# A change to a kernel

A Trainium2 kernel in raw Bass. Each change is traced through the code before it is run; then its result is given, and at the end why.

## The inputs

The reference program's inputs, by name, type and shape:

~~~text
L0_attn_x: float32 [16, 512, 256]
L0_attn_Wr: float32 [256, 256]
L0_attn_Wk: float32 [256, 256]
L0_attn_Wv: float32 [256, 256]
L0_attn_Wo: float32 [256, 256]
L0_attn_W1: float32 [1024, 256]
L0_attn_b1: float32 [1024]
L0_attn_W2: float32 [256, 1024]
L0_attn_b2: float32 [256]
L0_attn_ln1_g: float32 [256]
L0_attn_ln1_b: float32 [256]
L0_attn_ln2_g: float32 [256]
L0_attn_ln2_b: float32 [256]
L0_ffn_We: float32 [8, 256, 256]
L0_ffn_be: float32 [8, 256]
L0_ffn_Wg: float32 [256, 8]
L0_ffn_bg: float32 [8]
~~~

## The kernel

This version passes the check below. Parts that the changes do not touch are left out, as marked.

~~~python
import itertools
from contextlib import ExitStack
import concourse.bass as bass
from concourse import mybir
F32 = mybir.dt.float32
F32R = mybir.dt.float32r
U32 = mybir.dt.uint32
ALU = mybir.AluOpType
ACT = mybir.ActivationFunctionType
P = 128
B, T, D, F, E = 16, 512, 256, 1024, 8
STEPS = 16
N = STEPS * B
CHUNKS = T // STEPS
TILES = N // P
# ... lines 16 to 29 left out
LAG_Y = 1
LAG_S = 3
LAG_Z = 5
LAG_M = 6
LAG_F = 7
LIF_BEATS = CHUNKS + 4
FIRST_STEADY = LAG_F
LAST_FULL = CHUNKS - 1 + LAG_Y
LAST_BEAT = CHUNKS - 1 + LAG_F
FIRST_TAIL = CHUNKS + LAG_S
C_B1, C_B2, C_G1, C_BE1 = 0, FK, FK + DK, FK + 2 * DK
C_BG = C_BE1 + DK
C_IOTA = C_BG + TILES * E
C_ID = C_IOTA + E
C_G2 = C_ID + P
C_BE2 = C_G2 + D
C_BEXP = C_BE2 + TILES * D
C_ALL = C_BEXP + D
PIECE = DK * D
PIECE0 = DK * (D + E)
W1_PIECES = DK * F // PIECE
W2_PIECES = FK * D // PIECE
PIECES = W1_PIECES + W2_PIECES + E
RAW_SLOTS = 6
WARM = 5
BRIDGE = 14
BRIDGE_ATTN, BRIDGE_T, BRIDGE_W1 = 46, 4, 8
BRIDGE_Y = 12
TERM_SLOTS = E - 2
ROW_HH, ROW_LH, ROW_HL = 0, 32, 64
STACK = ROW_HL + E
STEADY = dict(y=(0, 1, 2, 3, 4), y_low=5, z_sum=5, spikes_h1=(), fin_sum=5,
              gate=(6, 7, 8, 9, 10, 11, 12, 13, 14, 15, 17, 19), add_e0=(18, 22),
              ln1_sum=8, ln1_stats=(9, 9), ln1_aggr=10, ln1_norm=12, x1_low=19,
# ... lines 64 to 83 stand in the diff
        self.k = k
    @property
    def edge(self):
        return self.k < FIRST_STEADY or self.k > LAST_FULL
    @property
    def split_y(self):
        return self.k >= FIRST_STEADY and self.has(LAG_RKV)
    @property
    def late(self):
        return self.k > LAST_FULL
    @property
    def ahead(self):
        return self.late and Beat(self.k - 1).late and self.has(LAG_S)
    @property
    def tail(self):
        return self.k >= FIRST_TAIL
    @property
    def last_m(self):
        return self.k == LAST_BEAT - LAG_F + LAG_M
    @property
    def early(self):
        return self.k < FIRST_STEADY
    @property
    def dve_spikes(self):
        return FK if self.edge else 0
    def value(self, per, lag, add=0):
        return per * (self.k - lag) + add
    def has(self, lag):
        return 0 <= self.k - lag < CHUNKS + (lag == LAG_X)
    def lif(self):
        return 0 <= self.k < LIF_BEATS
    def chunk(self, lag):
        return self.value(1, lag)
    def slot(self, lag, slots):
        return (self.k - lag) % slots
    def fills(self, add=0):
        done = lambda lag: min(max(self.k - lag, 0), CHUNKS)
        return 3 * done(LAG_RKV) + 4 * done(LAG_Y) + done(LAG_S) + add
    def w2_fills(self):
        return self.fills(-4 if Beat(self.k - 1).has(LAG_Y) else 0)
    def loads(self, lag, slots):
        return 16 * ((self.k - lag) // slots + 1)
def some(n):
    return n > 0
def build(nc, x_T, x_tok, w_rkv, w_o, w_1, w_2, w_e0, w_e, consts, out):
    with ExitStack() as ctx:
        def sb(name, shape, dt=F32):
            return ctx.enter_context(nc.sbuf_tensor(name, shape, dt))
        def sem(name):
            return ctx.enter_context(nc.semaphore(name))
# ... lines 134 to 151 left out
        xa = sb("xa", [P, TILES, D])
# ... lines 153 to 156 left out
        x1n = sb("x1n", [P, TILES, D])
# ... lines 158 to 166 left out
        odd_sum = sb("odd_sum", [P, 2, TILES, D])
        acc = sb("acc", [P, 2, TILES, D])
        res = sb("res", [P, TILES, D])
# ... lines 170 to 175 left out
        chosen = sb("chosen", [P, TILES, 2, E])
        gate = sb("gate", [P, 2, TILES, E])
        gate_parts = sb("gate_parts", [P, TILES, STACK], F32R)
        gate_T = sb("gate_T", [STACK, TILES, P], F32R)
        stats = [sb(f"stats{i}", [P, TILES, 6]) for i in range(4)]
        mv = [sb(f"mv{i}", [P, TILES, 2]) for i in range(4)]
        veps = [sb(f"veps{i}", [P, TILES]) for i in range(4)]
        shift = [sb(f"shift{i}", [P, TILES]) for i in range(4)]
        rstd = [sb(f"rstd{i}", [P, TILES]) for i in range(4)]
        ps_proj = ctx.enter_context(nc.psum_tensor("ps_proj", [P, 2, 2, N], F32))
        ps_attn = ctx.enter_context(nc.psum_tensor("ps_attn", [P, 2, 256], F32))
        ps_zx = ctx.enter_context(nc.psum_tensor("ps_zx", [P, 2, 256], F32))
        ps_e0 = ctx.enter_context(nc.psum_tensor("ps_e0", [P, TILES, 512], F32))
        ps_e = ctx.enter_context(nc.psum_tensor("ps_e", [P, 2, TILES, D], F32))
        consts_loaded = sem("consts_loaded")
        wrkv_loaded = [sem(f"wrkv_loaded{f}") for f in range(3)]
        wrkv_hi_ready, wrkv_lo_ready = sem("wrkv_hi_ready"), sem("wrkv_lo_ready")
        x_hi_ready, x_lo_ready = sem("x_hi_ready"), sem("x_lo_ready")
        xt_lowered = sem("xt_lowered")
        bias_hi_ready, bias_lo_ready = sem("bias_hi_ready"), sem("bias_lo_ready")
        wo_loaded, wo_hi_ready, wo_lo_ready = sem("wo_loaded"), sem("wo_hi_ready"), sem("wo_lo_ready")
        y_hi_ready, y_lo_ready = sem("y_hi_ready"), sem("y_lo_ready")
        raw_loaded = [sem(f"raw_loaded{i}") for i in range(RAW_SLOTS)]
        split_hi, w1_low_ready, low_written = sem("split_hi"), sem("w1_low_ready"), sem("low_written")
        raw_lowered = [sem(f"raw_lowered{i}") for i in range(RAW_SLOTS)]
        xt_loaded = [sem("xt_loaded0"), sem("xt_loaded1")]
        xa_loaded, xb_loaded = sem("xa_loaded"), sem("xb_loaded")
        out_stored = sem("out_stored")
        vec_set, pool_set = sem("vec_set"), sem("pool_set")
        proj_filled, proj_read = sem("proj_filled"), sem("proj_read")
        lif = sem("lif")
        state_steps = sem("state_steps")
        y_steps, attn_done, ln1_steps = sem("y_steps"), sem("attn_done"), sem("ln1_steps")
        x1n_ready, x1T_done, x1_ready = sem("x1n_ready"), sem("x1T_done"), sem("x1_ready")
        x1_hi_ready, x1_lo_ready = sem("x1_hi_ready"), sem("x1_lo_ready")
        s1_ready = sem("s1_ready")
        z_ready, zT_done, xb_ready = sem("z_ready"), sem("zT_done"), sem("xb_ready")
        ln2_steps, ln3_steps = sem("ln2_steps"), sem("ln3_steps")
        x3T_done, x3_hi_ready, x3_lo_ready = sem("x3T_done"), sem("x3_hi_ready"), sem("x3_lo_ready")
        rstd_ready = [sem(f"rstd_ready{i}") for i in range(4)]
        e0_done, expert_done = sem("e0_done"), sem("expert_done")
        gate_steps, gexp_ready = sem("gate_steps"), sem("gexp_ready")
        gateT_done, gateT_ready, bias_done = sem("gateT_done"), sem("gateT_ready"), sem("bias_done")
        e0_added, term_ready = sem("e0_added"), sem("term_ready")
        first_added, last_added, second_added = sem("first_added"), sem("last_added"), sem("second_added")
        even_added, odd_added = sem("even_added"), sem("odd_added")
        fin_steps, x3_ready, res_ready = sem("fin_steps"), sem("x3_ready"), sem("res_ready")
        Y_STEPS, LN1_STEPS, LN2_STEPS, LN3_STEPS, GATE_STEPS, FIN_STEPS = 2, 6, 8, 5, 15, 7
        ADDED = 16 * (E // 2 - 1)
        GATES_DONE = 13
        def experts_of(fill):
            if fill == E - 2:
                return (E - 1,), range(TILES)
            first = 1 + 2 * (fill // TILES)
            return (first, first + 1), (fill % TILES,)
# ... lines 231 to 233 left out
            if p < W1_PIECES:
                s = slice(p * PIECE, (p + 1) * PIECE)
                return w_1[:, s], w1_hi[:, s], w1_lo[:, s], PIECE
            p -= W1_PIECES
            if p < W2_PIECES:
                s = slice(p * PIECE, (p + 1) * PIECE)
                return w_2[:, s], w2_hi[:, s], w2_lo[:, s], PIECE
            p -= W2_PIECES
            if p == 0:
                return w_e0, we0_hi[:, :], we0_lo[:, :], PIECE0
            return w_e[p - 1], we_hi[:, p - 1, :], we_lo[:, p - 1, :], PIECE
        def pieces_in(k):
            per = {-2: range(0, 4), -1: range(4, 6), 0: range(6, 9), 1: range(9, 12), 2: range(12, 15), 3: range(15, 16)}
            return per.get(k, range(0))
        def negated(p):
            return p >= W1_PIECES
        def lowered_in(k):
            return [p for p in pieces_in(k - 1) if negated(p)]
        def bias_bank(k):
            return ps_attn if Beat(k).late else ps_zx
        def expert_bank(b, fill):
            if not b.tail:
                return ps_e[:, (b.slot(LAG_M, 2) * (E - 1) + fill) % 2]
            i = ((E - 1) * (b.k - FIRST_TAIL) + fill) % 4
# ... lines 258 to 264 stand in the diff
        block = ctx.enter_context(nc.Block())
        @block.sync
        def _(sp):
            def load_xt(b):
                if some(b.value(1, LAG_X + 1)):
                    sp.wait_ge(x_lo_ready, b.value(1, LAG_X + 1))
                s = b.slot(LAG_X, 2)
                sp.dma_start(xt[:, s], x_T[b.chunk(LAG_X)]).then_inc(xt_loaded[s], 16)
            def beat(b):
                if b.has(LAG_X) and b.k != LAG_X + 1:
                    load_xt(b)
                if b.k == LAG_X:
                    for f in range(3):
                        sp.dma_start(wrkv_raw[:, f, :], w_rkv[f]).then_inc(wrkv_loaded[f], 16)
                for p in pieces_in(b.k):
                    src, _, _, n = pieces_of(p)
                    if p >= RAW_SLOTS and not negated(p - RAW_SLOTS):
                        sp.wait_ge(w1_low_ready, p - RAW_SLOTS + 1)
                    if p >= RAW_SLOTS and negated(p - RAW_SLOTS):
                        sp.wait_ge(low_written, p - RAW_SLOTS - W1_PIECES + 1)
                    sp.dma_start(term[:, p % RAW_SLOTS, 0:n], src).then_inc(raw_loaded[p % RAW_SLOTS], 16)
                if b.k == LAG_X:
                    load_xt(Beat(LAG_X + 1))
                    sp.dma_start(cst[:], consts).then_inc(consts_loaded, 16)
                    sp.dma_start(wo[:], w_o).then_inc(wo_loaded, 16)
                if b.has(LAG_Y - 1):
                    if some(b.value(LN1_STEPS, LAG_Y, 1)):
                        sp.wait_ge(ln1_steps, b.value(LN1_STEPS, LAG_Y, 1))
                    sp.dma_start(xa[:], x_tok[b.chunk(LAG_Y - 1)]).then_inc(xa_loaded, 16)
                if b.has(LAG_Z - 1):
                    if some(b.value(LN2_STEPS, LAG_Z, LN2_STEPS)):
# ... lines 296 to 300 left out
        def _(pe):
# ... lines 302 to 309 left out
            def proj_bank(b, fill):
                if some(b.fills(fill - 1)):
# ... lines 312 to 327 left out
            def attn(b):
                pe.wait_ge(y_steps, b.value(Y_STEPS, LAG_Y, Y_STEPS))
                if some(b.value(DK, LAG_Y)):
                    pe.wait_ge(x1_ready, b.value(DK, LAG_Y))
                if some(b.value(1, LAG_M)):
# ... lines 333 to 353 left out
            def x1_T(b):
                pe.wait_ge(x1n_ready, b.value(1, LAG_Y, 1))
                transpose4(ps_attn, lambda k, j: x1n[:, j, k * P:(k + 1) * P], x1T_done)
# ... lines 357 to 359 left out
            def w2(b, fill):
                bank = proj_bank(b, fill)
                pe.wait_ge(s1_ready, b.value(FK, LAG_S, FK))
# ... lines 363 to 393 left out
            def expert0(b):
                pe.wait_ge(x3_lo_ready, b.value(1, LAG_M, 1))
                if some(b.value(2, LAG_M)):
# ... lines 397 to 402 left out
            def expert(b, fill):
                if b.tail and (b.k > FIRST_TAIL or fill > 1):
                    if b.k == FIRST_TAIL and fill < 4:
                        pe.wait_ge(proj_read, b.fills())
                    elif b.last_m and fill == E - 2:
# ... lines 408 to 410 left out
                elif some(b.value(E - 1, LAG_M, fill - 1)):
# ... lines 412 to 420 left out
            def gates_T(b):
                pe.wait_ge(gate_steps, b.value(GATE_STEPS, LAG_M, GATE_STEPS))
                if Beat(b.k - 1).late:
                    pe.wait_ge(fin_steps, b.value(FIN_STEPS, LAG_F, 1))
# ... lines 425 to 436 left out
            def z_T(b):
                pe.wait_ge(z_ready, b.value(2, LAG_Z, 2))
                if Beat(b.k - 1).late:
                    pe.wait_ge(x3_lo_ready, b.value(1, LAG_Z))
                elif b.has(LAG_F):
                    pe.wait_ge(fin_steps, b.value(FIN_STEPS, LAG_F, 1))
# ... lines 443 to 450 left out
            def tail(b):
# ... lines 452 to 466 left out
                after = Beat(b.k + 1)
# ... lines 468 to 470 left out
            def beat(b):
                edge = b.edge
                if b.tail:
                    if b.has(LAG_M):
                        tail(b)
                    return
                if b.k == LAG_S + 1:
                    pe.wait_ge(x1_ready, b.value(DK, LAG_Y))
                    bridge(ps_attn[:, 0, :], BRIDGE_Y)
                if b.has(LAG_Z) and edge and b.k < FIRST_STEADY:
                    z_T(b)
                if b.has(LAG_M) and b.k > LAG_M and not Beat(b.k - 1).late:
                    expert0(b)
                if b.has(LAG_Z) and edge and b.k > FIRST_STEADY:
                    z_T(b)
                if b.has(LAG_RKV) and not edge:
# ... lines 487 to 494 left out
                if b.has(LAG_Z) and not edge:
                    z_T(b)
                fill = 0
                if b.has(LAG_RKV):
                    for f in range(3):
                        if f == 2 or edge:
# ... lines 501 to 506 left out
                if b.has(LAG_Y) and b.early:
# ... lines 508 to 510 left out
                if b.has(LAG_S) and b.ahead:
                    for part in (0, 1):
                        expert(b, part)
                if b.has(LAG_S):
                    if b.k == LAG_S:
# ... lines 516 to 518 left out
                if b.has(LAG_M) and not b.early and not b.ahead:
                    expert(b, 0)
                if b.has(LAG_Y) and not b.early:
                    x1_T(b)
                if b.has(LAG_M) and not b.early:
                    for part in ((2,) if b.ahead else (1, 2)):
                        expert(b, part)
                if b.has(LAG_Y):
# ... lines 527 to 529 left out
                    if b.has(LAG_Z) and b.early:
                        x3_T(b)
                    w1(b, fill, (2, 3))
                if b.k == LAG_M - 1:
                    pe.wait_ge(low_written, PIECES - W1_PIECES)
                    expert0(Beat(LAG_M))
                    for part in (0, 1):
                        expert(Beat(LAG_M), part)
                if b.has(LAG_M):
                    for part in ((2, 3) if b.early else (3,)):
                        expert(b, part)
                if b.has(LAG_Z) and not b.early and not b.late:
                    x3_T(b)
                if b.has(LAG_M):
# ... lines 544 to 548 left out
                    after = Beat(b.k + 1)
                    if b.late and not after.tail:
                        expert0(after)
                    biases(b)
                    if b.late and after.tail:
# ... lines 554 to 558 left out
        def _(act):
# ... lines 560 to 576 left out
            def read_x1(b):
                slot = b.slot(LAG_Y, 4)
                if b.has(LAG_M) and not b.early:
                    read_expert(b, 0)
                act.wait_ge(x1T_done, b.value(1, LAG_Y, 1))
                if some(b.value(2, LAG_Y + 4, 2)):
                    act.wait_ge(z_ready, b.value(2, LAG_Y + 4, 2))
                if some(b.fills()):
# ... lines 585 to 590 left out
            def read_expert(b, fill):
                act.wait_ge(expert_done, b.value(E - 1, LAG_M, fill + 1))
                experts, tiles = experts_of(fill)
                bank = expert_bank(b, fill)
                for e in experts:
                    if e == 1:
                        if some(b.value(FIN_STEPS, LAG_M + 1)):
                            act.wait_ge(fin_steps, b.value(FIN_STEPS, LAG_M + 1))
                    elif some(b.value(ADDED, LAG_M + 1, 16 * (e // 2))):
                        act.wait_ge(odd_added if e % 2 else even_added, b.value(ADDED, LAG_M + 1, 16 * (e // 2)))
                if fill == 0:
                    act.wait_ge(gate_steps, b.value(GATE_STEPS, LAG_M, GATES_DONE))
                for e in experts:
                    for j in tiles:
                        dst = odd_sum[:, b.slot(LAG_M, 2), j, :] if e == 1 else term[:, e - 2, j * D:(j + 1) * D]
                        src = bank[:, e - experts[0] if len(experts) == 2 else j, :]
                        last = nc.scalar.activation(dst, src, ACT.Identity,
                                                    scale=gate[:, b.slot(LAG_M, 2), j, e:e + 1])
                last.then_inc(term_ready, 1)
# ... lines 610 to 622 left out
            def read_x3(b):
                act.wait_ge(x3T_done, b.value(1, LAG_Z, 1))
                if some(b.value(E - 1, LAG_Z + 2, E - 1)):
# ... lines 626 to 631 left out
            def high_y(b):
                if some(b.value(1, LAG_Y)):
                    act.wait_ge(attn_done, b.value(1, LAG_Y))
                copy(y_hi[:], y).then_inc(y_hi_ready, 1)
            def weight_low(p):
                _, _, lo, n = pieces_of(p)
                act.wait_ge(raw_lowered[p % RAW_SLOTS], 16 * ((p - W1_PIECES) // RAW_SLOTS + 1))
                negative(lo, term[:, p % RAW_SLOTS, 0:n]).then_inc(low_written, 1)
            def norm_x1(b):
                act.wait_ge(ln1_steps, b.value(LN1_STEPS, LAG_Y, LN1_STEPS))
                normalised(0, x1n, x1n).then_inc(x1n_ready, 1)
            def norm_x3(b):
                act.wait_ge(ln3_steps, b.value(LN3_STEPS, LAG_Z, LN3_STEPS))
                if b.has(LAG_M):
                    act.wait_ge(e0_added, b.value(2, LAG_M, 2))
                if some(b.value(1, LAG_Z)):
                    act.wait_ge(x3T_done, b.value(1, LAG_Z))
                normalised(2, x3, w).then_inc(x3_ready, 1)
            def weigh(b):
                act.wait_ge(gate_steps, b.value(GATE_STEPS, LAG_M, 7))
                nc.scalar.activation(gexp[:], gdiff[:], ACT.Exp).then_inc(gexp_ready, 1)
            def turned_gates(b):
                act.wait_ge(gateT_done, b.value(1, LAG_M, 1))
                if some(b.value(1, LAG_M)):
                    act.wait_ge(bias_done, b.value(1, LAG_M))
                copy(gate_T[:], ps_attn[0:STACK, :, 0:P]).then_inc(gateT_ready, 1)
            def leave(b):
                act.wait_ge(fin_steps, b.value(FIN_STEPS, LAG_F, FIN_STEPS))
                normalised(3, res_of(b), res_of(b)).then_inc(res_ready, 1)
                act.wait_ge(res_ready, b.value(1, LAG_F, 1))
                act.dma_start(out[b.chunk(LAG_F)], res_of(b)[:]).then_inc(out_stored, 16)
            def tail(b):
                if b.has(LAG_M):
# ... lines 665 to 680 stand in the diff
                    leave(b)
            def beat(b):
                if b.tail:
                    tail(b)
                    return
                if b.k == LAG_M:
                    act.wait_ge(low_written, PIECES - W1_PIECES)
                fill = 0
                if b.split_y:
                    act.wait_ge(y_steps, b.value(Y_STEPS, LAG_Y, Y_STEPS))
                    high_y(b)
                if b.has(LAG_RKV):
                    if b.has(LAG_Y):
                        act.wait_ge(y_steps, b.value(Y_STEPS, LAG_Y, Y_STEPS))
                    for f in range(3):
                        to_lif(b, f, 2 * f * B, 2, None)
                        if b.has(LAG_Y) and b.early and f == (0 if b.k == LAG_Y else 1):
                            norm_x1(b)
                        if b.k == LAG_RKV and f < 2:
                            for p in pieces_in(LAG_X)[1 + 2 * f:3 + 2 * f]:
                                weight_high(p)
                    fill += 3
                if b.has(LAG_M):
                    weigh(b)
# ... lines 705 to 708 left out
                if b.has(LAG_Y) and not b.early:
                    norm_x1(b)
                if b.has(LAG_Y) and b.early and b.k > LAG_Y:
# ... lines 712 to 714 left out
                if b.has(LAG_M) and b.early:
                    for part in (0, 1):
                        read_expert(b, part)
                if b.ahead:
                    for part in (0, 1):
                        read_expert(b, part)
                if b.has(LAG_S):
# ... lines 722 to 725 left out
                if b.has(LAG_Z) and b.early:
                    norm_x3(b)
                if b.has(LAG_Y) and not b.early:
                    read_x1(b)
                elif b.has(LAG_M) and not b.early and not b.ahead:
                    read_expert(b, 0)
                if b.has(LAG_M) and not b.early and not b.ahead:
                    read_expert(b, 1)
                if b.has(LAG_Y):
                    if b.has(LAG_S):
                        act.wait_ge(s1_ready, b.value(FK, LAG_S, FK))
# ... lines 737 to 740 left out
                if b.has(LAG_Z) and b.early:
                    read_x3(b)
                if b.has(LAG_M) and not b.early:
                    read_expert(b, 2)
# ... lines 745 to 748 left out
                if b.has(LAG_Z) and not b.early:
# ... lines 750 to 752 left out
                if b.has(LAG_M):
                    for part in ((2, 3) if b.early else (3,)):
                        read_expert(b, part)
                if b.k == LAG_RKV:
                    act.wait_ge(vec_set, 3)
                if b.k == LAG_Y:
                    act.wait_ge(wo_loaded, 16)
                    copy(wo_hi[:], wo[:]).then_inc(wo_hi_ready, 1)
                    act.wait_ge(consts_loaded, 16)
                    negative(bias_stack[:], bias_raw).then_inc(bias_hi_ready, 1)
                if b.has(LAG_Z) and not b.early and not b.late:
                    read_x3(b)
                if b.has(LAG_M):
                    turned_gates(b)
                if b.k == LAG_X:
                    split_x(b)
                    for f in range(3):
                        act.wait_ge(wrkv_loaded[f], 16)
                        negative(wrkv_hi[:, f, :], wrkv_raw[:, f, :]).then_inc(wrkv_hi_ready, 1)
                if not b.has(LAG_Y):
                    for p in pieces_in(b.k)[:1 if b.k == LAG_X else E]:
                        weight_high(p)
                if b.has(LAG_X) and b.k > LAG_X + 1:
                    low_x(b)
                if b.has(LAG_M):
                    for part in (4, 5, 6):
                        read_expert(b, part)
                        if part == 4 and b.has(LAG_Z) and b.late:
                            read_x3(b)
                if b.has(LAG_F):
                    leave(b)
            run_beats(beat)
            act.wait_ge(out_stored, 16 * CHUNKS)
        @block.vector
        def _(dve):
            v = nc.vector
            def spikes_view(slot, tile, tiles):
                return U[:, slot, :, tile * B:(tile + tiles) * B]
            def lif_part(b, c0, c1):
                s = b.k % 2
                done = lif
                before = b.value(2 * STEPS, 0)
                def membrane(t):
                    if some(before + 2 * t):
                        dve.wait_ge(done, before + 2 * t)
                    v.scalar_tensor_tensor(out=U[:, s, t, c0:c1], in0=V[:, c0:c1], scalar=0.5,
                                           in1=U[:, s, t, c0:c1], op0=ALU.mult, op1=ALU.add).then_inc(done, 1)
                def reset(t):
                    dve.wait_ge(done, before + 2 * t + 1)
                    u = U[:, s, t, c0:c1]
                    v.scalar_tensor_tensor(out=V[:, c0:c1], in0=u, scalar=THRESHOLD, in1=u,
                                           op0=ALU.is_lt, op1=ALU.mult).then_inc(done, 1)
                return membrane, reset
            def after(sem_, per, lag, b, n):
                dve.wait_ge(sem_, b.value(per, lag, n))
            def z_sum(b, k):
                if k == 0:
                    if some(b.value(1, LAG_Z)):
                        dve.wait_ge(zT_done, b.value(1, LAG_Z))
                    dve.wait_ge(x1_ready, b.value(DK, LAG_Z, DK))
# ... lines 813 to 817 left out
            def state_step(b, n):
                batch, part = divmod(n, 2 + BATCH)
                steps = slice(BATCH * batch, BATCH * (batch + 1))
                if some(b.value(STATE_STEPS, 0, n)):
# ... lines 822 to 827 left out
                elif part == 1:
# ... lines 829 to 831 left out
                else:
                    t = BATCH * batch + part - 2
                    if t == 0 and some(b.value(Y_STEPS, LAG_Y, Y_STEPS)):
# ... lines 835 to 838 left out
            def state_in_lif(b, slot):
                if not 0 <= b.k < CHUNKS:
# ... lines 841 to 844 left out
                elif slot >= 7 and batch < STEPS // BATCH - 1 and part < 2 + BATCH:
                    state_step(b, (2 + BATCH) * batch + part)
            def y_stage(b, step):
                if step < STATE_TAIL:
                    state_step(Beat(b.k - LAG_Y), STATE_STEPS - STATE_TAIL + step)
                    return
                after(state_steps, STATE_STEPS, LAG_Y, b, STATE_STEPS)
                if some(b.value(1, LAG_Y)):
# ... lines 853 to 868 left out
            def ln1_sum(b):
                dve.wait_ge(attn_done, b.value(1, LAG_Y, 1))
                dve.wait_ge(xa_loaded, b.value(16, LAG_Y, 16))
                if some(b.value(1, LAG_Y)):
                    dve.wait_ge(x1T_done, b.value(1, LAG_Y))
                v.tensor_tensor(x1n[:], xa[:], ps_attn[:], ALU.add).then_inc(ln1_steps, 1)
            def ln2_scale(b, j):
                if j == 0 and some(b.value(1, LAG_Z)):
# ... lines 877 to 882 left out
            def x1_low(b):
                dve.wait_ge(x1_ready, b.value(DK, LAG_Y, DK))
                dve.wait_ge(x1_hi_ready, b.value(DK, LAG_Y, DK))
                if some(b.fills()):
# ... lines 887 to 889 left out
            def x3_low(b):
                dve.wait_ge(x3_hi_ready, b.value(1, LAG_Z, 1))
                s = b.slot(LAG_Z, 2)
                if some(b.value(E - 1, LAG_Z + 2, E - 1)):
# ... lines 894 to 896 left out
            def gate_stage(b, step):
# ... lines 898 to 911 left out
                if step == 3:
                    chain(5)
                    v.tensor_copy(top_atf[:], top_at[:, :, 0:2]).then_inc(gate_steps, 1)
                    if some(b.value(1, LAG_M)):
# ... lines 916 to 937 left out
                if step == 9:
                    chain(12)
                    if some(b.value(E - 1, LAG_M + 2, E - 1)):
# ... lines 941 to 943 left out
                if step == 10:
                    chain(GATES_DONE)
                    if some(b.value(1, LAG_M)):
# ... lines 947 to 954 left out
            def add_e0(b, j):
                if j == 0:
                    dve.wait_ge(gate_steps, b.value(GATE_STEPS, LAG_M, GATES_DONE))
                    if some(b.value(FIN_STEPS, LAG_M + 1)):
                        dve.wait_ge(fin_steps, b.value(FIN_STEPS, LAG_M + 1))
                v.scalar_tensor_tensor(out=acc[:, b.slot(LAG_M, 2), j, :], in0=ps_e0[:, j, 0:D],
                                       scalar=gate[:, b.slot(LAG_M, 2), j, 0:1], in1=x3[:, j, :],
                                       op0=ALU.mult, op1=ALU.add).then_inc(e0_added, 1)
            def add_expert(b, fill):
# ... lines 964 to 966 left out
                total = acc[:, b.slot(LAG_M, 2)]
# ... lines 968 to 971 left out
                if fill == E - 2:
                    for j in tiles:
                        v.scalar_tensor_tensor(out=res_of(Beat(b.k + 1))[:, j, :], in0=bank[:, j, :],
                                               scalar=gate[:, b.slot(LAG_M, 2), j, experts[0]:experts[0] + 1],
                                               in1=total[:, j, :], op0=ALU.mult, op1=ALU.add).then_inc(fin_steps, 1)
                    return
                j, = tiles
                for n, e in enumerate(experts):
                    if n > 0:
                        dve.wait_ge(first_added, fill - 1)
                    op = v.scalar_tensor_tensor(out=total[:, j, :], in0=bank[:, n, :],
                                                scalar=gate[:, b.slot(LAG_M, 2), j, e:e + 1], in1=total[:, j, :],
                                                op0=ALU.mult, op1=ALU.add)
                    if n == 0:
                        op.then_inc(first_added, 1)
                op.then_inc(last_added, 1)
            def fin_stage(b, step):
                chain = lambda n: after(fin_steps, FIN_STEPS, LAG_F, b, n)
                if step == 0:
                    dve.wait_ge(bias_done, b.value(1, LAG_F, 1))
                    dve.wait_ge(term_ready, b.value(E - 1, LAG_F, E - 1))
                    last_term = term[:, E - 3, 0:PIECE].rearrange("p (j d) -> p j d", j=TILES)
                    v.tensor_tensor(last_term, last_term, bias_bank(b.k - 1)[:], ALU.add).then_inc(fin_steps, 1)
# ... lines 995 to 1003 stand in the diff
                        if b.k == LAST_BEAT or j == 0:
                            chain(2 if b.k < LAST_BEAT else j + 1)
                        bn_stats(3, j, res_of(b)[:, j, :], fin_steps)
                if step == 3:
                    if b.k == LAST_BEAT:
                        dve.wait_ge(res_ready, b.value(1, LAG_F))
                    bn_aggr(b, 3, fin_steps, FIN_STEPS, LAG_F, 4)
                if step == 4:
                    mean_shift(b, 3, fin_steps, LAG_F)
            def split_w1(b, slot):
                if slot >= 0 and slot % 8 == 5 and slot // 8 < len(pieces_in(b.k - 1)):
                    p = pieces_in(b.k - 1)[slot // 8]
                    if not negated(p):
                        _, hi, lo, n = pieces_of(p)
                        dve.wait_ge(split_hi, p + 1)
                        v.tensor_tensor(lo, term[:, p % RAW_SLOTS, 0:n], hi.bitcast(F32),
                                        ALU.subtract).then_inc(w1_low_ready, 1)
            def x_low_second():
                dve.wait_ge(x_hi_ready, 2)
                v.scalar_tensor_tensor(out=x_lo[:], in0=xt[:, 1], scalar=-1.0, in1=x_hi[:].bitcast(F32),
                                       op0=ALU.mult, op1=ALU.subtract).then_inc(x_lo_ready, 1)
            def bias_low():
                dve.wait_ge(bias_hi_ready, 1)
# ... lines 1027 to 1029 left out
            def next_sum(b):
                dve.wait_ge(lif, b.value(2 * STEPS, 0, 2 * STEPS))
                z_sum(Beat(b.k + 1), 0)
                z_sum(Beat(b.k + 1), 1)
            def tail(b):
# ... lines 1035 to 1039 left out
                if b.k == FIRST_TAIL:
# ... lines 1041 to 1054 left out
                if b.k > FIRST_TAIL:
                    fin_stage(Beat(b.k - 1), 4)
# ... lines 1057 to 1080 left out
                x3_low(b)
                if Beat(b.k + 1).has(LAG_Z):
# ... lines 1083 to 1088 left out
            def last_experts(b):
# ... lines 1090 to 1092 left out
                add_e0(b, 0)
                add_e0(b, 1)
                gate_stage(b, 10)
                gate_stage(b, 11)
                for fill in (2, 3):
                    add_expert(b, fill)
                fin_stage(b, 1)
                fin_stage(b, 2)
                add_expert(b, 4)
                fin_stage(b, 3)
                total = acc[:, b.slot(LAG_M, 2)]
                dve.wait_ge(second_added, 16)
                dve.wait_ge(last_added, 3)
                v.tensor_tensor(total, total, odd_sum[:, b.slot(LAG_M, 2)], ALU.add).then_inc(last_added, 1)
                add_expert(b, 5)
                fin_stage(b, 4)
                dve.wait_ge(bias_done, b.value(1, LAG_M, 1))
                dve.wait_ge(last_added, 5)
                v.tensor_tensor(total, total, bias_bank(b.k)[:], ALU.add).then_inc(last_added, 1)
                add_expert(b, 6)
            def side(b, slot):
                split_w1(b, slot)
                if b.k == 0 and slot == 2:
                    x_low_second()
# ... lines 1117 to 1123 stand in the diff
                        z_sum(b, 1)
                if b.has(LAG_Y):
                    for step in range(5):
                        if slot == at["y"][step]:
                            y_stage(b, step)
                if b.split_y and slot == at["y_low"]:
                    dve.wait_ge(y_hi_ready, b.k - FIRST_STEADY + 1)
                    v.tensor_tensor(y_lo[:], y, y_hi[:].bitcast(F32), ALU.subtract).then_inc(y_lo_ready, 1)
                if b.k == LAG_S and slot == STEPS:
                    dve.wait_ge(wo_hi_ready, 1)
                    v.tensor_tensor(wo_lo[:], wo[:], wo_hi[:].bitcast(F32), ALU.subtract).then_inc(wo_lo_ready, 1)
                if b.has(LAG_S) and b.dve_spikes:
                    for ft in range(FK):
                        if slot == at["spikes_h1"][ft]:
                            spikes_h1(b, ft)
                if b.has(LAG_F) and slot == (at["fin_sum"] if not b.late or Beat(b.k - 1).late else -1):
                    fin_stage(b, 0)
                if b.has(LAG_Z):
                    for j in range(TILES):
                        if slot == at["ln2_stats"][j]:
                            if j == 0:
                                dve.wait_ge(zT_done, b.value(1, LAG_Z, 1))
                            bn_stats(1, j, ps_zx[:, j, :], ln2_steps)
                    if slot == at["ln2_aggr"]:
                        bn_aggr(b, 1, ln2_steps, LN2_STEPS, LAG_Z, 2)
                if b.has(LAG_Y):
                    if slot == at["ln1_sum"]:
                        ln1_sum(b)
                    for j in range(TILES):
                        if slot == at["ln1_stats"][j]:
                            if j == 0:
                                after(ln1_steps, LN1_STEPS, LAG_Y, b, 1)
                            bn_stats(0, j, x1n[:, j, :], ln1_steps)
                    if slot == at["ln1_aggr"]:
                        bn_aggr(b, 0, ln1_steps, LN1_STEPS, LAG_Y, 3)
                    if slot == at["ln1_norm"]:
                        mean_shift(b, 0, ln1_steps, LAG_Y)
                if b.has(LAG_M):
                    for step in range(12):
                        if slot == at["gate"][step]:
                            gate_stage(b, step)
                if b.has(LAG_Y) and slot == X1_LOW.get(b.k, at["x1_low"]):
                    x1_low(b)
                if b.has(LAG_Z):
                    for j in range(TILES):
                        if slot == at["ln2_scale"][j]:
# ... lines 1170 to 1172 left out
                    if slot == at["ln2_add"]:
# ... lines 1174 to 1178 left out
                    if slot == at["ln3_stats"]:
# ... lines 1180 to 1182 left out
                    if slot == at["ln3_aggr"]:
                        bn_aggr(b, 2, ln3_steps, LN3_STEPS, LAG_Z, 2)
                if b.has(LAG_M):
                    for j in range(TILES):
                        if slot == at["add_e0"][j]:
                            add_e0(b, j)
                if b.has(LAG_Z) and slot == at["ln3_shift"]:
                    mean_shift(b, 2, ln3_steps, LAG_Z)
                if b.has(LAG_F):
                    if slot == at["fin_add"]:
                        fin_stage(b, 1)
                    if slot == at["fin_stats"]:
                        fin_stage(b, 2)
                    if slot == at["fin_aggr"]:
                        fin_stage(b, 3)
                if b.has(LAG_Z) and slot == at["x3_low"]:
                    x3_low(b)
                if slot == 2 * STEPS - 1 and Beat(b.k + 1).tail:
                    next_sum(b)
                if b.has(LAG_F) and slot == at["fin_shift"]:
                    fin_stage(b, 4)
            def lif_columns(b):
                has = [0 <= b.k - lag < CHUNKS for lag in (0, 2, 4)]
                edges = [0, COL_H1, COL_H2, COLS]
                return edges[has.index(True)], edges[3 - has[::-1].index(True)]
            def spikes_h1(b, ft):
                if ft == 0 and some(b.w2_fills()):
# ... lines 1210 to 1213 left out
            def beat(b):
                if 0 < b.k <= LIF_BEATS:
                    dve.wait_ge(lif, b.value(2 * STEPS, 0))
                if b.has(LAG_Z) and b.tail:
                    tail(b)
# ... lines 1219 to 1222 left out
                if b.k == LAST_BEAT:
# ... lines 1224 to 1227 left out
                if b.lif():
                    c0, c1 = lif_columns(b)
                    if some(b.fills()):
# ... lines 1231 to 1254 left out
        def _(pool):
# ... lines 1256 to 1261 left out
            def spikes_h1(b, part):
                if part == 0:
                    if some(b.value(2 * STEPS, 0)):
                        pool.wait_ge(lif, b.value(2 * STEPS, 0))
                    if some(b.w2_fills()):
# ... lines 1267 to 1282 left out
            def add_even(b, lag, e):
# ... lines 1284 to 1286 left out
                if some(b.value(ADDED, lag, 16 * (e // 2 - 1))):
                    pool.wait_ge(even_added, b.value(ADDED, lag, 16 * (e // 2 - 1)))
                g.dma_start(acc[:, b.slot(lag, 2)].rearrange("p j d -> p (j d)"), term[:, e - 2, 0:PIECE],
                            accum_op=ALU.add).then_inc(even_added, 16)
            def add_odd(b, lag, e):
                pool.wait_ge(term_ready, b.value(E - 1, lag, term_fills(e)))
                if some(b.value(ADDED, lag, 16 * (e // 2 - 1))):
# ... lines 1294 to 1296 left out
                g.dma_start(odd_sum[:, b.slot(lag, 2)].rearrange("p j d -> p (j d)"), term[:, e - 2, 0:PIECE],
                            accum_op=ALU.add).then_inc(odd_added, 16)
            def add_bias(b):
                pool.wait_ge(xb_loaded, b.value(16, LAG_Z, 16))
                g.dma_start(xb[:], x_tok[b.chunk(LAG_Z)], accum_op=ALU.add).then_inc(xb_ready, 16)
            def beat(b):
                has_y, has_z, has_m, has_f = (b.has(lag) for lag in (LAG_Y, LAG_Z, LAG_M, LAG_F))
                if b.tail:
                    tail(b)
                    return
                if b.has(LAG_S):
                    for part in range((FK - b.dve_spikes) // 2):
                        spikes_h1(b, part)
                if has_z and b.late and not Beat(b.k - 1).late:
                    add_bias(b)
                if has_f:
                    add_even(b, LAG_F, 4)
                    add_odd(b, LAG_F, 5)
                if has_z and not b.late:
                    add_bias(b)
                if has_z and b.early:
# ... lines 1318 to 1322 left out
                if has_f:
                    add_even(b, LAG_F, 6)
                if has_z and not b.early and not b.late:
                    reciprocal_std(b, 1, ln2_steps, LN2_STEPS, LAG_Z, 4)
                if has_f:
                    add_odd(b, LAG_F, 7)
# ... lines 1329 to 1334 left out
                if b.late and Beat(b.k + 1).has(LAG_Z):
                    add_bias(Beat(b.k + 1))
                if has_f:
                    reciprocal_std(b, 3, fin_steps, FIN_STEPS, LAG_F, 6)
                if has_m:
                    add_odd(b, LAG_M, 3)
                if Beat(b.k + 1).tail:
                    add_even(b, LAG_M, 4)
                    add_odd(b, LAG_M, 5)
                for p in lowered_in(b.k + 1):
                    lower_weight(p)
            def tail(b):
                if b.has(LAG_Z):
                    reciprocal_std(b, 1, ln2_steps, LN2_STEPS, LAG_Z, 4)
                if b.k < LAST_BEAT:
                    add_even(b, LAG_F, 6)
                    add_odd(b, LAG_F, 7)
                if b.last_m:
                    pool.wait_ge(term_ready, b.value(E - 1, LAG_M, 2))
                    g.dma_start(odd_sum[:, b.slot(LAG_M, 2)].rearrange("p j d -> p (j d)"), term[:, 0, 0:PIECE],
                                accum_op=ALU.add).then_inc(second_added, 16)
                if b.has(LAG_Z):
                    reciprocal_std(b, 2, ln3_steps, LN3_STEPS, LAG_Z, 4)
                    add_even(b, LAG_M, 2)
                    if Beat(b.k + 1).has(LAG_Z):
                        add_bias(Beat(b.k + 1))
                if b.has(LAG_Z):
                    add_odd(b, LAG_M, 3)
                    add_even(b, LAG_M, 4)
                if b.k == FIRST_TAIL:
                    add_odd(b, LAG_M, 5)
                reciprocal_std(b, 3, fin_steps, FIN_STEPS, LAG_F, 6)
                if b.has(LAG_Z) and b.k > FIRST_TAIL:
                    add_odd(b, LAG_M, 5)
            g.memset(neg_half[:], -0.5).then_inc(pool_set, 1)
            pool.wait_ge(pool_set, 1)
            run_beats(beat)
def kernel(**inputs):
    import numpy as np
    import concourse.bacc as bacc
    from concourse.bass_utils import run_bass_kernel_spmd
    a = {k: np.asarray(v) for k, v in inputs.items()}
    x = a["L0_attn_x"]
    by_time = x.transpose(1, 0, 2).reshape(CHUNKS, N, D)
    col = lambda v, n: v.reshape(n, P).T
    wide = lambda v: np.broadcast_to(v.reshape(1, -1), (P, v.size))
    k_first = lambda m: m.reshape(m.shape[0] // P, P, m.shape[1]).transpose(1, 0, 2)
    we = a["L0_ffn_We"]
    bias_rows = np.zeros((P, D), np.float32)
    for row in (ROW_HH, ROW_LH, ROW_HL):
        bias_rows[row:row + E] = a["L0_ffn_be"]
    consts = np.concatenate([
        col(a["L0_attn_b1"], FK), col(a["L0_attn_b2"], DK), col(a["L0_attn_ln1_g"], DK),
        col(a["L0_attn_ln1_b"], DK), wide(a["L0_ffn_bg"]), wide(a["L0_ffn_bg"]),
        wide(np.arange(E, dtype=np.float32)), np.eye(P, dtype=np.float32),
        wide(a["L0_attn_ln2_g"]), wide(a["L0_attn_ln2_b"]), wide(a["L0_attn_ln2_b"]), bias_rows], axis=1)
    arrays = {
        "x_T": np.concatenate([by_time.transpose(0, 2, 1).reshape(CHUNKS, DK, P, N).transpose(0, 2, 1, 3),
                               np.zeros((1, P, DK, N), np.float32)]),
        "x_tok": by_time.reshape(CHUNKS, TILES, P, D).transpose(0, 2, 1, 3),
# ... lines 1395 to 1407 left out
    out = nc.dram_tensor("out", (CHUNKS, P, TILES, D), F32, kind="ExternalOutput").ap()
# ... lines 1409 to 1412 left out
~~~

## The check

Each version is built for the chip and then run in the instruction-level simulator with its race detector on. The run must end, and the outputs must be finite and agree with the reference within bounds. A version can fail by a data race, a semaphore race, a deadlock, NaN or inf, wrong values, a read of memory that it has not written, or a refusal by the build. The simulator fills memory that was never written with NaN and refuses most reads of bytes that still belong to an earlier tile.

## Change 1, to the kernel above

~~~diff
--- before.py
+++ after.py
@@ -64,20 +64,21 @@
               ln2_stats=(11, 12), ln2_aggr=13, ln2_scale=(16, 17), ln2_add=19,
               ln3_stats=20, ln3_aggr=21, ln3_shift=24, x3_low=30,
               fin_add=24, fin_stats=25, fin_aggr=26, fin_shift=29)
-FILL = dict(z_sum=-1, y=(-1,) * 5, spikes_h1=(0, 1, 2, 3, 3, 5, 6, 8), fin_sum=-1,
+FILL = dict(z_sum=-1, y=(-1,) * 5, spikes_h1=(-1, -1, -1, -1, 0, 1, 3, 5), fin_sum=-1,
             gate=(4, 5, 6, 7, 8, 10, 10, 11, 11, 12, 24, 26), add_e0=(13, 14),
-            ln1_sum=4, ln1_stats=(5, 6), ln1_aggr=7, ln1_norm=10, x1_low=17,
+            ln1_sum=2, ln1_stats=(3, 4), ln1_aggr=5, ln1_norm=8, x1_low=17,
             ln2_stats=(0, 0), ln2_aggr=1, ln2_scale=(5, 6), ln2_add=9,
             ln3_stats=10, ln3_aggr=11, ln3_shift=15, x3_low=28,
             fin_add=24, fin_stats=25, fin_aggr=26, fin_shift=31)
+FILL_S = dict(FILL, spikes_h1=(0, 1, 2, 3, 3, 5, 6, 8), ln1_sum=4, ln1_stats=(5, 6), ln1_aggr=7, ln1_norm=10)
 FIRST_Y = dict(FILL, ln1_sum=6, ln1_stats=(7, 8), ln1_aggr=9, ln1_norm=13)
-X1_LOW = {1: 23, 2: 18, 3: 21, 4: 21, 6: 17}
+X1_LOW = {1: 23, 3: 19, 4: 21, 6: 15}
 DRAIN = dict(z_sum=-1, y=(-1,) * 5, spikes_h1=(-1,) * FK, fin_sum=9,
              gate=(-1, -1, -1, -1, 0, 1, 2, 3, 4, 4, 6, 7), add_e0=(11, 12),
              ln1_sum=-1, ln1_stats=(-1, -1), ln1_aggr=-1, ln1_norm=4, x1_low=-1,
              ln2_stats=(0, 1), ln2_aggr=2, ln2_scale=(3, 5), ln2_add=8,
-             ln3_stats=9, ln3_aggr=10, ln3_shift=14, x3_low=23,
-             fin_add=17, fin_stats=18, fin_aggr=19, fin_shift=31)
+             ln3_stats=9, ln3_aggr=10, ln3_shift=16, x3_low=25,
+             fin_add=20, fin_stats=21, fin_aggr=22, fin_shift=31)
 LAST_S = dict(DRAIN, ln3_shift=18, fin_add=22, fin_stats=23, fin_aggr=24, x3_low=26)
 class Beat:
     def __init__(self, k):
@@ -258,7 +259,7 @@
             first = (FIRST_TAIL - LAG_M) * (E - 1) % 2
             return ps_e[:, (first + i) % 2] if i < 2 else ps_proj[:, i - 2]
         def res_of(b):
-            return x1n if b.k == LAST_BEAT else res
+            return x1n if b.k == LAST_BEAT else xa if b.k == FIRST_TAIL else res
         def run_beats(beat):
             for k in range(LAG_X, LAST_BEAT + 1):
                 beat(Beat(k))
@@ -665,16 +666,17 @@
                     weigh(b)
                     for part in (0, 1):
                         read_expert(b, part)
-                if b.k == FIRST_TAIL + 1:
-                    leave(Beat(FIRST_TAIL))
                 if b.has(LAG_Z):
-                    for part in (2, 3, 4):
+                    for part in (2, 3):
                         read_expert(b, part)
                     norm_x3(b)
                 if b.has(LAG_M):
                     turned_gates(b)
                 if b.has(LAG_Z):
+                    read_expert(b, 4)
                     read_x3(b)
+                    if b.k == FIRST_TAIL + 1:
+                        leave(Beat(FIRST_TAIL))
                     for part in (5, 6):
                         read_expert(b, part)
                 if b.k > FIRST_TAIL:
@@ -995,9 +997,10 @@
                 if step == 1:
                     dve.wait_ge(even_added, b.value(ADDED, LAG_F, ADDED))
                     dve.wait_ge(odd_added, b.value(ADDED, LAG_F, ADDED))
-                    if some(b.value(16, LAG_F)):
-                        dve.wait_ge(out_stored, b.value(16, LAG_F))
-                    v.tensor_tensor(res[:], acc[:, b.slot(LAG_F, 2)], odd_sum[:, b.slot(LAG_F, 2)],
+                    stored = b.value(16, LAG_F, -16 if b.k in (FIRST_TAIL, FIRST_TAIL + 1) else 0)
+                    if some(stored):
+                        dve.wait_ge(out_stored, stored)
+                    v.tensor_tensor(res_of(b)[:], acc[:, b.slot(LAG_F, 2)], odd_sum[:, b.slot(LAG_F, 2)],
                                     ALU.add).then_inc(fin_steps, 1)
                 if step == 2:
                     for j in range(TILES):
@@ -1117,7 +1120,7 @@
                 if b.k == LAG_Y + 1 and slot == 2 * STEPS - 1:
                     bias_low()
                 state_in_lif(b, slot)
-                at = STEADY if not b.edge else FIRST_Y if b.k == LAG_Y else FILL if b.early else LAST_S if Beat(b.k + 1).tail else DRAIN
+                at = STEADY if not b.edge else FIRST_Y if b.k == LAG_Y else FILL_S if b.k == LAG_S + 1 else FILL if b.early else LAST_S if Beat(b.k + 1).tail else DRAIN
                 if b.has(LAG_Z):
                     if slot == at["z_sum"]:
                         z_sum(b, 0)
~~~

### Trace

1. The diff, in order.
 - `FILL`, new `FILL_S`, `X1_LOW` and `DRAIN` move the slots of `spikes_h1`, ln1, `x1_low`, ln3 and fin work on the Vector queue. `FILL_S` is picked at `b.k == LAG_S + 1`.
 - `res_of`: beat 35 now uses `xa`; beat 38 keeps `x1n`; the rest keep `res`.
 - ACT `tail`: `leave(Beat(FIRST_TAIL))` moves from before the expert reads to after `read_x3(b)`; `read_expert(b, 4)` moves after `turned_gates(b)`.
 - `fin_stage` step 1: the `out_stored` wait is lowered by 16 in beats 35 and 36, and the output is `res_of(b)`.
 - `side`: `at` gains the `FILL_S` case.

2. Numbers. CHUNKS = 512/16 = 32, so `FIRST_STEADY` = 7, `LAST_FULL` = 32, `FIRST_TAIL` = 35 and `LAST_BEAT` = 38. `has(LAG_F)` covers beats 7 to 38, `has(LAG_Z)` 5 to 36 and `has(LAG_M)` 6 to 37. Beat 34 finishes chunk 27, beat 35 chunk 28, beat 36 chunk 29.

3. Slot tables. Is each name present? `FILL_S` is `dict(FILL, ...)` and carries every key. It serves beat 4 only; beat 1 has `FIRST_Y`. `X1_LOW` loses key 2, so beat 2 falls back to slot 17. In `FILL` the order is ln1_sum 2, stats 3 and 4, aggr 5, norm 8, then x1_low 17 (15 in beat 6, 19 in beat 3). Producers stay before consumers on the Vector queue.

4. `spikes_h1` at -1 in `FILL`. `has(LAG_S)` with early beats gives 3, 4, 5, 6; beat 4 keeps the former slots through `FILL_S`. Beats 3, 5 and 6 place the first four at slot -1, a slot that `DRAIN` already uses for all eight. The waits inside `spikes_h1` (`w2_fills`) travel with the call. Its body and the slot loop are left out, so no fault is shown here.

5. `DRAIN`: ln3_shift 16 follows ln3_aggr 10, and x3_low 25 follows. fin_add 20, fin_stats 21, fin_aggr 22 and fin_shift 31 keep their order. It applies to beat 33; beat 34 uses `LAST_S`. Closed.

6. `xa` as the result of beat 35: is it still wanted as an input? Loads happen under `b.has(LAG_Y - 1)`, ending at beat 31 with chunk 31. `ln1_sum` reads it last in beat 32 on the Vector engine, after `xa_loaded`. The step 1 write in beat 35 is later on that engine, beyond the `ln1_steps` waits. `xa` is [P, TILES, D] float32 like `res`. The buffer is free, and `leave` uses `res_of(b)` both for its operand and for its DMA.

7. `read_expert(b, 4)` after `turned_gates`: can it hang? In the tail `i = (7*(k-35)+fill) % 4`, so the bank of fill 4 is next wanted by fill 1 of the following beat. Fills 5 and 6 need fills 1 and 2, read earlier on ACT. The next beat's expert needs `x3_lo_ready`, which follows `read_x3`, now after fill 4. Pool's `reciprocal_std(b, 2, ...)` precedes its expert adds and waits on ln3 only. No cycle shows; the order inside the PE `tail` is left out.

8. The lowered wait on bytes of `res`. Beat 34: 16*27 = 432, chunk 26 stored. Beat 35: 448-16 = 432, but it writes `xa`, so chunk 27 may still be leaving `res`. Beat 36: 464-16 = 448, intended as chunk 27 stored. Beat 37: 16*30 = 480, every store to chunk 29. As totals, these cover the reuse of `res`.

9. Is 448 in beat 36 unambiguous? Chunk 27's DMA and chunk 28's DMA both add to `out_stored`. `leave(Beat(35))` no longer follows a wait for chunk 27's store, since beat 35 waits only for 432. The Trainium skill's DMA page states that two in-flight DMAs on one semaphore can satisfy a count by mixed increments, and that completion is not FIFO per issuing engine. Whether the Vector wait of beat 36 comes before chunk 28's DMA issue depends on the Vector `tail`, left out. This is a possible semaphore race.

10. What else did the old wait protect? `leave(b)` calls `normalised(3, ...)`, which by its index uses `rstd[3]` and `shift[3]`. There is one such buffer, rewritten every beat: Pool's `reciprocal_std(b, 3, fin_steps, FIN_STEPS, LAG_F, 6)` produces `rstd[3]` once fin step 3 is done. Formerly fin step 1 of beat 36 waited for 464, which is chunk 28 stored, hence `leave(Beat(35))` finished, before `bn_aggr` could release Pool.

11. Beat 35 against `leave(Beat(34))`: 448 fell to 432. ACT issues `leave(Beat(34))` and waits on its `res_ready` before `weigh` of beat 35, and the gate chain of beat 35 needs `gexp_ready`. That probably orders it, if the gate stage precedes fin step 3 in the left-out Vector tail.

12. Beat 36 against `leave(Beat(35))`: is Pool's new `rstd[3]` ordered after ACT's read? ACT in beat 36 runs `weigh`, reads 0 to 3, `norm_x3`, `turned_gates`, read 4, `read_x3`, then `leave(Beat(35))`, then reads 5 and 6. Pool before `reciprocal_std(b, 3, ...)` runs `add_even(b, LAG_M, 2)`, `add_odd(.., 3)` and `add_even(.., 4)`, which need experts up to 4, that is fills 0 to 3. All are earlier on ACT than `leave`. Vector fin step 1 waits for beat 35's expert adds and 448; `x3_low` waits for `read_x3`, again earlier than `leave`. None of these waits implies that `leave` has read `rstd[3]`.

13. Does step 3 close it? `if b.k == LAST_BEAT: dve.wait_ge(res_ready, b.value(1, LAG_F))` is exactly that guard, and it is for beat 38 only, the beat that skips the step 1 wait. Beat 36 has none, and the later place of `leave` widens the gap. `reciprocal_std` is left out, but its arguments name only its own steps, and the beat 38 guard suggests that it has no such wait inside.

14. Weighing. The reuse of `xa` is sound and no cycle appears. The strongest fault is Pool overwriting `rstd[3]` for beat 36 while ACT's delayed `leave(Beat(35))` may still read it, with no printed ordering. The mixed `out_stored` count is second and depends on left-out order. The forecast is a data race.

Verdict before the run: it fails with a data race (chance of passing: 27 in 100).

### Result

The version failed with a data race.

~~~text
RaceCondition: Single-core race (core 0)
WRITE(rstd3) without proper synchronization with prior op READ(rstd3) which is Activation instruction #1402, but this WRITE is only synchronized with Activation instructions through #1395.
Prior Instruction I-10933 : ACT Activation wait:S[fin_steps]>=203 out=[dt.float32@xa_set:[[512, 128], [1, 256]]] in=[dt.float32@xa_set:[[512, 128], [1, 256]], dt.float32@shift3_set:[[2, 128], [1, 1]], dt.float32@rstd3_set:[[2, 128], [1, 1]], 0] func=ActivationFunctionType.Identity 
Current Instruction I-19915 :  PL TensorTensor wait:S[rstd_ready3]>=59 out=[dt.float32@rstd3_set:[[2, 128], [1, 2]]] in=[dt.float32@veps3_set:[[2, 128], [1, 2]], dt.float32@neg_half_set:[[2, 128], [1, 2]]] op=AluOpType.pow  update:S[rstd_ready3]++1
~~~

## Trying a fix

Step 12 found it: 203 is ACT's `fin_steps` wait in `leave(Beat(35))`, which reads `rstd3`; 59 is Pool's own `rstd_ready3` wait, in beat 36. Pool must wait for `res_ready`; waiting there delays no Vector work. Step 9's 448 needs chunk 27 stored before chunk 28's DMA.

~~~diff
--- before.py
+++ after.py
@@ -677,4 +677,5 @@
                     read_x3(b)
                     if b.k == FIRST_TAIL + 1:
+                        act.wait_ge(out_stored, 16 * (FIRST_TAIL - LAG_F))
                         leave(Beat(FIRST_TAIL))
                     for part in (5, 6):
@@ -1367,4 +1368,5 @@
                 if b.k == FIRST_TAIL:
                     add_odd(b, LAG_M, 5)
+                pool.wait_ge(res_ready, b.value(1, LAG_F))
                 reciprocal_std(b, 3, fin_steps, FIN_STEPS, LAG_F, 6)
                 if b.has(LAG_Z) and b.k > FIRST_TAIL:
~~~

In beat 36 Pool waits for `res_ready` 29, raised by the last activation of `leave(Beat(35))`, so both reads of `rstd3` are done. That `leave` needs only Pool work placed earlier, so no cycle is expected. The ACT wait for 448 puts chunk 28's increments after the 28 counted stores. The remaining risk is another fault in the tail, such as a buffer whose reuse the old `out_stored` wait also ordered, in lines left out. Chance of passing: 80 in 100.

The patched version passed the check.

The run confirms the order for `rstd3`: a cure in the check, not run on a chip. The ACT wait had no run alone, and it gives up overlap with chunk 27's store. "needs" is too strong: ordering after Vector's wait would also do, which rests on left-out lines. "delays no Vector work" is not shown: in beat 36 `add_odd(b, LAG_M, 5)` follows Pool's wait, and the next beat's step 1 needs it. "must" is too strong as well: a `res_ready` wait on Vector before fin step 3, as in beat 38, would also order Pool's write, if the left-out lines of the Vector `tail` make no cycle with it.

## Why change 1 failed

The deciding rule comes from the Trainium skill's architecture overview: engines run in parallel, and only semaphores order them. Before the change, fin step 1 of beat 36 waited for `out_stored` 464, which implied that `leave(Beat(35))` had finished, so the store wait also protected `rstd[3]`. A chip could therefore scale chunk 28 by the next chunk's `rstd`; not run.

The trace in hindsight. The forecast was right, and by the real cause. Steps 10 and 12 decided it, and the message settles step 12's pair. Two details are false without touching the forecast. Step 1 has `leave(Beat(FIRST_TAIL))` move from before the expert reads, but it stood after reads 0 and 1 and before reads 2 to 4. Step 7 has Pool's `reciprocal_std(b, 2, ...)` precede its expert adds, but `add_even(b, LAG_F, 6)` and `add_odd(b, LAG_F, 7)` come before it; only the `LAG_M` adds follow.

Step 11's "probably orders it" is a guess for beat 35, and no message settles it; the patched version's Pool wait, which asks for 28 there, makes that order certain. Step 13 on `reciprocal_std`'s body rests on left-out lines; the result confirms that no wait inside it covers this pair.

Step 9's second fault, chunks 27 and 28 sharing `out_stored`, is not what the run reported. The patched version rules it out for chunk 28 by ACT's wait for 448, so no run shows whether it was real.

To carry over. When a wait is lowered or removed, check what else it ordered, here the single `rstd[3]` that the delayed `leave` still reads.
